# A change to a kernel

A Trainium2 kernel in raw Bass. Each change is traced through the code before it is run; then its result is given, and at the end why.

## The reference

~~~python
import numpy as np
import jax
import jax.numpy as jnp
def _softmax(x, axis=-1):
    return jax.nn.softmax(x, axis=axis)
def _gelu(x):
    return jax.nn.gelu(x, approximate=True)
def _silu(x):
    return jax.nn.silu(x)
def _sigmoid(x):
    return jax.nn.sigmoid(x)
def _layernorm(x, axis=-1, eps=1e-05):
    m = jnp.mean(x, axis=axis, keepdims=True)
    v = jnp.var(x, axis=axis, keepdims=True)
    return (x - m) / jnp.sqrt(v + eps)
def _scatter_add(tgt, idx, src, axis=0):
    return tgt.at[idx].add(src)
def _segment_sum(src, seg, n):
    return jax.ops.segment_sum(src, seg, n)
kernel_name = 'mk_gnn_resnorm_d1_gnn_r8_a44dc2'
def setup_inputs(seed: int=0):
    np.random.seed(seed)
    _w = jnp.asarray
    def _rec_inputs():
        import jax
        import jax.numpy as jnp
        _gk = jax.random.key(seed)
        x = -6.415e-05 + 1 * jax.random.normal(jax.random.fold_in(_gk, 1), (1250, 512), jnp.float32)
        src = jax.random.randint(jax.random.fold_in(_gk, 2), (40000,), 0, 1250, jnp.int32)
        dst = jax.random.randint(jax.random.fold_in(_gk, 3), (40000,), 0, 1250, jnp.int32)
        _o = jnp.argsort(dst, stable=True)
        src = src[_o]
        dst = dst[_o]
        edge_type_32 = jax.random.randint(jax.random.fold_in(_gk, 12), (40000,), 0, 32, jnp.int32)
        edge_weight1 = jax.random.uniform(jax.random.fold_in(_gk, 13), (40000, 1), jnp.float32, 0.0, 0.999996)
        return (x, src, dst, edge_type_32, edge_weight1)
    x, src, dst, edge_type_32, edge_weight1 = _rec_inputs()
    def _L0_gnn_setup():
        import jax, jax.numpy as jnp
        import numpy as np
        N_NODES = 2500
        N_EDGES = 40000
        IN_FEAT = 512
        OUT_FEAT = 512
        NUM_RELS = 32
        NUM_BASES = 8
        key = jax.random.key(seed)
        ks = jax.random.split(key, 8)
        x = jax.random.normal(ks[0], (N_NODES, IN_FEAT), dtype=jnp.float32)
        bases = jax.random.normal(ks[1], (NUM_BASES, IN_FEAT, OUT_FEAT), dtype=jnp.float32) * (1.0 / np.sqrt(IN_FEAT))
        w_comp = jax.random.normal(ks[2], (NUM_RELS, NUM_BASES), dtype=jnp.float32) * (1.0 / np.sqrt(NUM_BASES))
        h_bias = jnp.zeros((OUT_FEAT,), dtype=jnp.float32)
        norm = jax.random.uniform(ks[3], (N_EDGES, 1), dtype=jnp.float32)
        src = jax.random.randint(ks[4], (N_EDGES,), 0, N_NODES, dtype=jnp.int32)
        dst = jax.random.randint(ks[5], (N_EDGES,), 0, N_NODES, dtype=jnp.int32)
        etype = jnp.sort(jax.random.randint(ks[6], (N_EDGES,), 0, NUM_RELS, dtype=jnp.int32))
        return {'x': x, 'bases': bases, 'w_comp': w_comp, 'h_bias': h_bias, 'norm': norm, 'src': src, 'dst': dst, 'etype': etype}
    _L0_gnn_all = _L0_gnn_setup()
    _L0_gnn_in = {k: v for k, v in _L0_gnn_all.items() if k in ('bases', 'w_comp', 'h_bias')}
    del _L0_gnn_all
    return {'x': x, 'src': src, 'dst': dst, 'edge_type_32': edge_type_32, 'edge_weight1': edge_weight1, 'L0_gnn_bases': _L0_gnn_in['bases'], 'L0_gnn_w_comp': _L0_gnn_in['w_comp'], 'L0_gnn_h_bias': _L0_gnn_in['h_bias']}
def reference(x, src, dst, edge_type_32, edge_weight1, L0_gnn_bases, L0_gnn_w_comp, L0_gnn_h_bias):
    import jax
    import jax.numpy as jnp
    def _L0_gnn_ref(x, bases, w_comp, h_bias, norm, src, dst, etype):
        import jax, jax.numpy as jnp
        import numpy as np
        N_NODES = 2500
        N_EDGES = 40000
        IN_FEAT = 512
        OUT_FEAT = 512
        NUM_RELS = 32
        NUM_BASES = 8
        n_nodes = x.shape[0]
        weight = jnp.einsum('rb,bio->rio', w_comp, bases)
        h_rel = jnp.einsum('ni,rio->rno', x, weight)
        msg = h_rel[etype, src] * norm
        out = jax.ops.segment_sum(msg, dst, num_segments=n_nodes)
        out = out + h_bias
        return out
    x = _layernorm(x + _L0_gnn_ref(x, L0_gnn_bases, L0_gnn_w_comp, L0_gnn_h_bias, edge_weight1, src, dst, edge_type_32), axis=-1)
    return x
_drawn_inputs = setup_inputs
def setup_inputs(seed=0):
    import zlib
    import numpy as np
    out = dict(_drawn_inputs(seed))
    spreads = {'L0_gnn_h_bias': (0.0, 0.277)}
    factors = {}
    for name, (base, spread) in spreads.items():
        noise = np.random.default_rng([zlib.crc32(name.encode()), seed]).standard_normal(out[name].shape)
        drawn = base * np.exp(spread * noise) if base else spread * noise
        out[name] = jnp.asarray(drawn.astype(out[name].dtype))
    for name, factor in factors.items():
        out[name] = (out[name] * factor).astype(out[name].dtype)
    return out
~~~

## The kernel

This version passes the check below.

~~~python
from contextlib import ExitStack
import concourse.bass as bass
from concourse import mybir
ALU = mybir.AluOpType
ACT = mybir.ActivationFunctionType
AX_X = mybir.AxisListType.X
F32 = mybir.dt.float32
I32 = mybir.dt.int32
U32 = mybir.dt.uint32
BF16 = mybir.dt.bfloat16
F32R = mybir.dt.float32r
P = 128
EPS = 1e-5
WIN = 8
BLK = P
HALF = BLK // 2
RING = 5 * HALF
SLOTS = 8
LATE = 8
EARLY = 8
PARTS = 4
UNIT = 4
WARM = 0
LAG = 4
SPLIT = 2
GEN = 50
POOL_PLANES = 16
def rgcn_resnorm(nc, x, src, dst, etype, weight, bases, w_comp, h_bias, out):
    N, F = x.shape
    E = src.shape[0]
    R, NB = w_comp.shape
    T = -(-E // P)
    LAST = E - (T - 1) * P
    TC = -(-T // P)
    IC = F // P
    PL = IC * NB
    NBLK = -(-N // BLK)
    TPB = E * BLK // (N * P)
    NPT = BLK // TPB
    UNITS = PL // UNIT
    CUNITS = NB // UNIT
    LOWS = SPLIT * CUNITS
    HEAD = TPB + LATE
    GPB = TPB // SLOTS
    NG = -(-T // SLOTS)
    TAIL = HEAD + (NBLK - 2) * TPB
    Q = P // R
    SB = 4
    BT = SB * Q
    QN = -(-T // Q)
    NSB = -(-QN // SB)
    LATEQ = P * R // (2 * F)
    PRE = 1
    assert E * BLK == TPB * N * P and LAST * 2 == P and NG % 2 == 0 and T == (NG - 1) * SLOTS + 1
    assert HEAD % SLOTS == 0 and PL == TPB and N % GEN == 0 and LATEQ == UNIT
    assert 2 * (NSB - 1) <= HEAD and 2 * SPLIT * NB <= HEAD
    assert NPT * (TPB * 2 - 1 + HEAD - TPB + EARLY) - RING < BLK + NPT * LATE
    with ExitStack() as ctx:
        def sb(name, shape, dt=F32, stack=ctx):
            return stack.enter_context(nc.sbuf_tensor(name, shape, dt))
        def psum(name, shape):
            return ctx.enter_context(nc.psum_tensor(name, shape, F32))
        def sem(name):
            return ctx.enter_context(nc.semaphore(name))
        rows = sb("rows", [P, SLOTS, F])
        sums = sb("sums", [P, PL, RING + WIN])
        hot8 = sb("hot8", [P, 2, SLOTS, WIN])
        win = sb("win", [P, 2, SLOTS, NB, WIN])
        unit_f = sb("unit_f", [P, 2, UNIT, BLK])
        unit_h = sb("unit_h", [P, 2, UNIT, BLK], F32R)
        unit_l = sb("unit_l", [P, 2, UNIT, BLK], F32R)
        xres = sb("xres", [P, F])
        y = sb("y", [P, F])
        stats = sb("stats", [P, 6])
        mv = sb("mv", [P, 2])
        sd = sb("sd", [P, 4])
        bases_h = sb("bases_h", [P, SPLIT * NB, F], F32R)
        bases_l = sb("bases_l", [P, SPLIT * NB, F], F32R)
        bases_f = sb("bases_f", [P, (IC - SPLIT) * NB, F])
        idx = sb("idx", [P, TC * P], U32)
        rel = sb("rel", [P, TC * P])
        dstc = sb("dstc", [P, TC * P])
        wgt = sb("wgt", [P, TC * P])
        coef = sb("coef", [P, NSB * BT, NB])
        idx_s = sb("idx_s", [P, 2, SLOTS], U32)
        pos_row = sb("pos_row", [1, TC * P], I32)
        flag = sb("flag", [1, 1], I32)
        ident = sb("ident", [P, P])
        ones = sb("ones", [P, 1])
        zero = sb("zero", [P, 1])
        eps = sb("eps", [P, 1])
        node_iota = sb("node_iota", [P, GEN])
        part_no = sb("part_no", [P, 1])
        rel_of_part = sb("rel_of_part", [P, Q])
        tile_nodes = sb("tile_nodes", [P, TC])
        bias_all = sb("bias_all", [P, F])
        w_diag = sb("w_diag", [P, Q * NB])
        w_part = sb("w_part", [P, 3, Q * NB], BF16)
        w_rest = sb("w_rest", [P, 2, Q * NB])
        et_b = sb("et_b", [P, TC, P], BF16)
        et_all = sb("et_all", [P, 2, SB, P], BF16)
        et_hot = sb("et_hot", [P, 2, SB, P], BF16)
        base = sb("base", [P, TC])
        top = sb("top", [P, TC])
        chk = sb("chk", [P, 4, TC])
        bad = sb("bad", [P, 1])
        pos = sb("pos", [P, 4, TC])
        rel_f = sb("rel_f", [P, TC, P])
        wgt_t = sb("wgt_t", [P, TC, P])
        dst_f = sb("dst_f", [P, TC, P])
        flat_win = [win[:, g, :, :, :].rearrange("p t b n -> p (t b n)") for g in range(2)]
        flat_unit = unit_f[:, :, :, :].rearrange("p g j n -> p (g j n)")
        def early(flat, at=0):
            return flat[:, at:at + TC * P].rearrange("p (c e) -> p c e", e=P)
        src_f = early(flat_win[0])
        pick = bases_f[:, (IC - SPLIT) * NB - LATEQ:, :].rearrange("p b f -> p (b f)").bitcast(BF16)
        src_i = early(flat_unit).bitcast(I32)
        et_i = early(flat_unit, TC * P).bitcast(I32)
        dst_i = early(flat_win[1]).bitcast(I32)
        gidx = idx_s[:, 0, 0:2]
        gwin = win[:, :, :, :, :].rearrange("p g t b n -> p (g t b n)")[:, 0:NB * GEN].rearrange("p (b n) -> p b n", b=NB)
        gsum = sums[:, :, 0:GEN]
        banks = psum("banks", [P, 8, 512])
        part = banks[:, 0:PARTS, 0:PL * WIN]
        type_ps = banks[:, 4, :]
        coef_bank = banks[:, 5, :]
        out_ps = banks[:, 6, :]
        small_ps = banks[:, 7, :]
        src_in, dst_in, et_in, wgt_in = sem("src_in"), sem("dst_in"), sem("et_in"), sem("wgt_in")
        const_in = sem("const_in")
        basesf_in = sem("basesf_in")
        raw_in = [sem(f"raw_in{i}") for i in range(4)]
        high_ready, low_ready = sem("high_ready"), sem("low_ready")
        consts, pool_c, swept = sem("consts"), sem("pool_c"), sem("swept")
        cleared, prep, chained, picked = sem("cleared"), sem("prep"), sem("chained"), sem("picked")
        transposed, tables = sem("transposed"), sem("tables")
        type_done, type_copied, hot_ready, coef_done, coef_ready = (
            sem("type_done"), sem("type_copied"), sem("hot_ready"), sem("coef_done"), sem("coef_ready"))
        row_in = [sem(f"row_in{s}") for s in range(SLOTS)]
        idx_in = [sem("idx_in0"), sem("idx_in1")]
        flag_ready = sem("flag_ready")
        turns, dve_turns, act_turns = sem("turns"), sem("dve_turns"), sem("act_turns")
        hot8_ready, win_ready, part_ready, part_added = (
            sem("hot8_ready"), sem("win_ready"), sem("part_ready"), sem("part_added"))
        folded, unit_copied, unit_split, unit_free = sem("folded"), sem("unit_copied"), sem("unit_split"), sem("unit_free")
        cleaned = sem("cleaned")
        block_done, evacuated = sem("block_done"), sem("evacuated")
        x_in, out_written = sem("x_in"), sem("out_written")
        norm_v, norm_a = sem("norm_v"), sem("norm_a")
        g_step, g_idx, g_win, g_mm = sem("g_step"), sem("g_idx"), sem("g_win"), sem("g_mm")
        g_row = [sem("g_row0"), sem("g_row1")]
        g_base = [sem(f"g_base{i}") for i in range(4)]
        g_used, g_done = sem("g_used"), sem("g_done")
        g_sum, g_out, g_v, g_a, g_x, g_w = sem("g_sum"), sem("g_out"), sem("g_v"), sem("g_a"), sem("g_x"), sem("g_w")
        TL = T - (TC - 1) * P
        full = (TC - 1) * P * P
        raw = (y[:, :], xres[:, :]) + tuple(unit_f[:, i, :, :].rearrange("p j n -> p (j n)") for i in range(2))
        QUARTERS = (IC - SPLIT) * NB // LATEQ
        def load_quarter(eng, i):
            p = SPLIT * NB + i * LATEQ
            eng.dma_start(bases_f[:, i * LATEQ:(i + 1) * LATEQ, :],
                          bases[p % NB:p % NB + LATEQ, p // NB * P:(p // NB + 1) * P, :].rearrange("b p o -> p b o")).then_inc(basesf_in, 16)
        with nc.Block() as block:
            @block.sync
            def _(sp):
                for n, (a, t, s) in enumerate(((src, src_i, src_in), (dst, dst_i, dst_in), (etype, et_i, et_in),
                                               (weight.rearrange("e o -> (e o)"), wgt_t, wgt_in))):
                    sp.dma_start(t[:, 0:TC - 1, :], a[0:full].rearrange("(c p e) -> p c e", p=P, e=P)).then_inc(s, 16)
                    sp.wait_ge(cleared, n + 1)
                    sp.dma_start(t[0:TL - 1, TC - 1, :], a[full:full + (TL - 1) * P].rearrange("(p e) -> p e", e=P)).then_inc(s, 16)
                    half = a[E - LAST:E].unsqueeze(0)
                    sp.dma_start(t[TL - 1:TL, TC - 1, 0:LAST], half).then_inc(s, 16)
                    if n < 3:
                        sp.dma_start(t[TL - 1:TL, TC - 1, LAST:P], half).then_inc(s, 16)
                sp.wait_ge(cleared, 5)
                for j in range(Q):
                    sp.dma_start(w_diag[R * j:R * j + R, NB * j:NB * j + NB], w_comp).then_inc(const_in, 16)
                sp.dma_start(bias_all[:, :], h_bias.partition_broadcast(P)).then_inc(const_in, 16)
                for i in range(QUARTERS - 1):
                    load_quarter(sp, i)
                sp.wait_ge(flag_ready, 1)
                ok = sp.value_load(flag[0:1, 0:1], min_val=0, max_val=1)
                with sp.If(ok == 1):
                    def stage(g, par, wait):
                        if wait is not None:
                            sp.wait_ge(row_in[SLOTS - 1], wait)
                        sp.dma_start(idx_s[:, par, :], idx[:, bass.ds(g * SLOTS, SLOTS)]).then_inc(idx_in[par], 16)
                    def load_raw(i):
                        if i >= 4:
                            sp.wait_ge(low_ready, i - 3)
                        sp.dma_start(raw[i % 4], bases[i % NB, i // NB * P:(i // NB + 1) * P, :]).then_inc(raw_in[i % 4], 16)
                    for g in range(1, HEAD // SLOTS + 1):
                        stage(g, g % 2, 16 * g - 16 if g >= 2 else None)
                        for i in range(4 * g - 4, min(4 * g, SPLIT * NB)):
                            load_raw(i)
                    with sp.Fori((HEAD // SLOTS + 1) // 2, NG // 2) as h:
                        stage(2 * h, 0, 32 * h - 16)
                        stage(2 * h + 1, 1, 32 * h)
                with sp.Else():
                    with sp.Fori(0, N // GEN) as w:
                        for p in range(SPLIT * NB):
                            sp.wait_ge(g_used, w * (SPLIT * NB) + p + 1)
                            sp.dma_start(rows[:, 4 + p % 4, :], bases[p % NB, p // NB * P:(p // NB + 1) * P, :]).then_inc(g_base[p % 4], 16)
            @block.gpsimd
            def _(pool):
                nc.gpsimd.memset(ident[:, :], 0.0).then_inc(pool_c, 1)
                pool.wait_ge(pool_c, 1)
                nc.gpsimd.affine_select(out=ident[:, :], in_=ident[:, :], compare_op=ALU.not_equal, fill=1.0,
                                        base=0, pattern=[[-1, P]], channel_multiplier=1).then_inc(consts, 1)
                nc.gpsimd.iota(node_iota[:, :], [[1, GEN]], base=0, channel_multiplier=0,
                               allow_small_or_imprecise_dtypes=True).then_inc(consts, 1)
                nc.gpsimd.iota(tile_nodes[:, :], [[NPT * P, TC]], base=0, channel_multiplier=NPT,
                               allow_small_or_imprecise_dtypes=True).then_inc(consts, 1)
                nc.gpsimd.iota(part_no[:, :], [[1, 1]], base=0, channel_multiplier=1,
                               allow_small_or_imprecise_dtypes=True).then_inc(consts, 1)
                nc.gpsimd.memset(sums[:, 0:POOL_PLANES, :], 0.0).then_inc(swept, 1)
                def gather(s, index):
                    return pool.indirect_dma_start(rows[:, s, :], None, x, bass.IndirectOffsetOnAxis(index, 0))
                pool.wait_ge(tables, 1)
                for s in range(SLOTS):
                    gather(s, idx[:, s:s + 1]).then_inc(row_in[s], 16)
                pool.wait_ge(flag_ready, 1)
                ok = pool.value_load(flag[0:1, 0:1], min_val=0, max_val=1)
                with pool.If(ok == 1):
                    def group(par, idx_wait, first_tile, slots=SLOTS):
                        pool.wait_ge(idx_in[par], idx_wait)
                        pool.sem_inc(turns, 1)
                        for s in range(slots):
                            pool.wait_ge(part_ready, first_tile + s - SLOTS + 1)
                            pool.sem_inc(turns, 1)
                            gather(s, idx_s[:, par, s:s + 1]).then_inc(row_in[s], 16)
                    group(1, 16, SLOTS)
                    with pool.Fori(1, NG // 2 - 1) as h:
                        group(0, 16 * h, 2 * SLOTS * h)
                        group(1, 16 * h + 16, 2 * SLOTS * h + SLOTS)
                    h = NG // 2 - 1
                    group(0, 16 * h, 2 * SLOTS * h)
                    group(1, 16 * h + 16, 2 * SLOTS * h + SLOTS, 1)
                with pool.Else():
                    for s in range(SLOTS):
                        pool.wait_ge(row_in[s], 16)
                    def general(i, b):
                        pool.wait_ge(g_idx, i + 1)
                        pool.sem_inc(turns, 1)
                        gather(b, gidx[:, b:b + 1]).then_inc(g_row[b], 16)
                    with pool.Fori(0, N // GEN) as w:
                        with pool.Fori(0, T // 2) as h:
                            general(w * T + 2 * h, 0)
                            general(w * T + 2 * h + 1, 1)
                        general(w * T + T - 1, 0)
            @block.tensor
            def _(pe):
                pe.wait_ge(consts, 1)
                def table(n, a, s, v):
                    pe.wait_ge(s, v)
                    for c in range(TC):
                        m = nc.tensor.transpose(banks[:, n, c * P:(c + 1) * P], a[:, c, :], ident[:, :])
                    m.then_inc(transposed, 1)
                def types(i):
                    pe.wait_ge(hot_ready, 1)
                    pe.wait_ge(picked, 1)
                    if i >= 1:
                        pe.wait_ge(type_copied, i)
                    for q in range(i * SB, min(QN, i * SB + SB)):
                        c, t = q * Q // P, q * Q % P
                        m = nc.tensor.matmul(type_ps[:, (q - i * SB) * P:(q - i * SB + 1) * P],
                                             pick[:, t * R:(t + Q) * R], et_b[:, c, :],
                                             start=True, stop=True)
                    m.then_inc(type_done, 1)
                def coefs(i):
                    if i + 1 < NSB:
                        types(i + 1)
                    pe.wait_ge(hot_ready, i + 2)
                    if i >= 1:
                        pe.wait_ge(coef_ready, i)
                    nq = min(SB, QN - i * SB)
                    for q in range(nq):
                        for w in range(3):
                            m = nc.tensor.matmul(coef_bank[:, q * Q * NB:(q + 1) * Q * NB], et_hot[:, i % 2, q, :],
                                                 w_part[:, w, :], start=(w == 0), stop=(w == 2))
                    m.then_inc(coef_done, 1)
                table(0, src_f, prep, 1)
                table(1, rel_f, prep, 2)
                types(0)
                table(2, wgt_t, wgt_in, 48)
                pe.wait_ge(prep, 3)
                for c in range(TC):
                    nc.tensor.transpose(small_ps[0:1, c * P:(c + 1) * P], pos[:, 3, c:c + 1], ident[:, :])
                nc.tensor.matmul(out_ps[0:1, 0:1], bad[:, 0:1], ones[:, 0:1], start=True, stop=True).then_inc(transposed, 1)
                table(3, dst_f, prep, 3)
                for i in range(PRE):
                    coefs(i)
                pe.wait_ge(tables, 4)
                pe.wait_ge(flag_ready, 1)
                ok = pe.value_load(flag[0:1, 0:1], min_val=0, max_val=1)
                with pe.If(ok == 1):
                    def tile_product(t, s, par, row_wait, win_wait):
                        pe.wait_ge(row_in[s], row_wait)
                        if s == 0:
                            pe.wait_ge(win_ready, win_wait)
                        pe.wait_ge(part_added, t - PARTS + 2 if not isinstance(t, int) or t >= PARTS else 1)
                        for c in range(IC):
                            m = nc.tensor.matmul(part[:, s % PARTS, c * NB * WIN:(c + 1) * NB * WIN],
                                                 rows[:, s, c * P:(c + 1) * P], win[:, par, s, :, :],
                                                 start=True, stop=True)
                        m.then_inc(part_ready, 1)
                    def plane_product(k, p):
                        u, j, b = p // UNIT, p % UNIT, p // UNIT % 2
                        if p == 0:
                            pe.wait_ge(evacuated, k + 1)
                        first, last = p == 0, p == PL - 1
                        if p < SPLIT * NB:
                            if j == 0:
                                pe.wait_ge(unit_split, k * LOWS + u + 1)
                            nc.tensor.matmul(out_ps, unit_h[:, b, j, :], bases_h[:, p, :], start=first, stop=False)
                            nc.tensor.matmul(out_ps, unit_l[:, b, j, :], bases_h[:, p, :], start=False, stop=False)
                            m = nc.tensor.matmul(out_ps, unit_h[:, b, j, :], bases_l[:, p, :], start=False, stop=last)
                        else:
                            if j == 0:
                                pe.wait_ge(unit_copied, k * UNITS + u + 1)
                            m = nc.tensor.matmul(out_ps, unit_f[:, b, j, :], bases_f[:, p - SPLIT * NB, :], start=first, stop=last)
                        if last:
                            m.then_inc(block_done, 1)
                        elif j == UNIT - 1:
                            m.then_inc(unit_free, 1)
                    for t in range(HEAD):
                        g = t // SLOTS
                        tile_product(t, t % SLOTS, g % 2, g * 16 + 16, g + 1)
                        if t % 2 == 0 and t // 2 + PRE < NSB:
                            coefs(t // 2 + PRE)
                        for _ in range(WARM):
                            nc.tensor.matmul(out_ps, pick[:, 0:P], pick[:, 0:F], start=True, stop=True)
                    pe.wait_ge(basesf_in, 16 * QUARTERS)
                    pe.wait_ge(low_ready, SPLIT * NB)
                    with pe.Fori(0, NBLK - 2) as k:
                        for p in range(PL):
                            g = (HEAD + p) // SLOTS
                            tile_product(k * TPB + (HEAD + p), p % SLOTS, g % 2, k * (GPB * 16) + (g * 16 + 16), k * GPB + (g + 1))
                            if p >= LAG:
                                plane_product(k, p - LAG)
                        for p in range(PL - LAG, PL):
                            plane_product(k, p)
                    for p in range(PL + LAG):
                        t = TAIL + p
                        if t < T:
                            g = t // SLOTS
                            tile_product(t, t % SLOTS, g % 2, g * 16 + 16, g + 1)
                        if p >= LAG:
                            plane_product(NBLK - 2, p - LAG)
                    for p in range(PL):
                        plane_product(NBLK - 1, p)
                with pe.Else():
                    for i in range(PRE, NSB):
                        coefs(i)
                    pe.wait_ge(basesf_in, 16 * QUARTERS)
                    with pe.Fori(0, N // GEN) as w:
                        def product(i, b, row_wait, first):
                            pe.wait_ge(g_row[b], row_wait)
                            pe.wait_ge(g_win, i + 1)
                            for c in range(IC):
                                m = nc.tensor.matmul(banks[:, c, 0:NB * GEN], rows[:, b, c * P:(c + 1) * P],
                                                     gwin[:, :, :], start=first, stop=False, skip_group_check=True)
                            m.then_inc(g_mm, 1)
                        pe.wait_ge(g_sum, w + 1)
                        product(w * T, 0, 16 * (T // 2 + 1) * w + 16, True)
                        product(w * T + 1, 1, 16 * (T // 2) * w + 16, False)
                        with pe.Fori(1, T // 2) as h:
                            product(w * T + 2 * h, 0, 16 * (T // 2 + 1) * w + 16 * h + 16, False)
                            product(w * T + 2 * h + 1, 1, 16 * (T // 2) * w + 16 * h + 16, False)
                        product(w * T + T - 1, 0, 16 * (T // 2 + 1) * w + 16 * (T // 2 + 1), False)
                        pe.wait_ge(g_sum, w + 2)
                        pe.wait_ge(g_out, w + 1)
                        for p in range(PL):
                            if p < SPLIT * NB:
                                pe.wait_ge(g_base[p % 4], 16 * (SPLIT * NB // 4) * w + 16 * (p // 4) + 16)
                                right = rows[:, 4 + p % 4, :]
                            else:
                                right = bases_f[:, p - SPLIT * NB, :]
                            m = nc.tensor.matmul(out_ps[0:GEN, :], gsum[:, p, :], right, start=(p == 0), stop=(p == PL - 1))
                            if p < SPLIT * NB:
                                m.then_inc(g_used, 1)
                        m.then_inc(g_done, 1)
            @block.vector
            def _(dve):
                v = nc.vector
                n_chain = [0]
                def chain(ins):
                    n_chain[0] += 1
                    ins.then_inc(chained, 1)
                    dve.wait_ge(chained, n_chain[0])
                v.memset(zero[:, :], 0.0).then_inc(swept, 1)
                for a in (src_i, dst_i, et_i):
                    v.memset(a[:, TC - 1, :], 0).then_inc(cleared, 1)
                v.memset(wgt_t[:, TC - 1, :], 0.0).then_inc(cleared, 1)
                v.memset(w_diag[:, :], 0.0).then_inc(cleared, 1)
                v.memset(ones[:, :], 1.0)
                v.memset(eps[:, :], EPS)
                dve.wait_ge(src_in, 64)
                v.tensor_copy(src_f, src_i[:, :, :]).then_inc(prep, 1)
                dve.wait_ge(consts, 4)
                for j in range(1, Q):
                    r = v.tensor_scalar(rel_of_part[:, j:j + 1], part_no[:, :], float(R * j), float(-R), ALU.is_ge, ALU.mult)
                chain(r)
                dve.wait_ge(transposed, 1)
                v.tensor_copy(idx[:, :], banks[:, 0, 0:TC * P]).then_inc(tables, 1)
                chain(v.tensor_tensor(rel_of_part[:, 0:1], part_no[:, :], rel_of_part[:, 1:2], ALU.add))
                for j in range(2, Q):
                    chain(v.tensor_tensor(rel_of_part[:, 0:1], rel_of_part[:, 0:1], rel_of_part[:, j:j + 1], ALU.add))
                dve.wait_ge(dst_in, 64)
                chain(v.tensor_copy(dst_f[:, :, :], dst_i[:, :, :]))
                v.tensor_reduce(base[:, :], dst_f[:, :, :], AX_X, ALU.min)
                chain(v.tensor_reduce(top[:, :], dst_f[:, :, :], AX_X, ALU.max))
                v.tensor_tensor(rel_f[:, :, :], dst_f[:, :, :], base[:, :].unsqueeze(2).to_broadcast([P, TC, P]),
                                ALU.subtract).then_inc(prep, 1)
                dve.wait_ge(et_in, 64)
                v.tensor_copy(et_b[:, :, :], et_i[:, :, :]).then_inc(hot_ready, 1)
                v.tensor_tensor(chk[:, 0, :], top[:, :], base[:, :], ALU.subtract)
                v.tensor_tensor(chk[:, 1, :], tile_nodes[:, :], base[:, :], ALU.subtract)
                chain(v.tensor_tensor(chk[:, 2, :], top[:, :], tile_nodes[:, :], ALU.subtract))
                v.tensor_scalar(chk[:, 0, :], chk[:, 0, :], float(WIN), None, ALU.is_ge)
                v.tensor_scalar(chk[:, 1, :], chk[:, 1, :], float(NPT * LATE), None, ALU.is_gt)
                v.tensor_scalar(chk[:, 2, :], chk[:, 2, :], float(NPT * EARLY), None, ALU.is_gt)
                for m in range(1, 4):
                    r = v.tensor_scalar(pos[:, m - 1, :], base[:, :], float(m * RING), float(-RING), ALU.is_ge, ALU.mult)
                chain(r)
                v.tensor_tensor(chk[:, 0, :], chk[:, 0, :], chk[:, 1, :], ALU.add)
                v.tensor_tensor(pos[:, 0, :], pos[:, 0, :], pos[:, 1, :], ALU.add)
                chain(v.tensor_tensor(pos[:, 2, :], pos[:, 2, :], base[:, :], ALU.add))
                v.tensor_tensor(pos[:, 3, :], pos[:, 0, :], pos[:, 2, :], ALU.add)
                chain(v.tensor_tensor(chk[:, 3, :], chk[:, 0, :], chk[:, 2, :], ALU.add))
                chain(v.tensor_reduce(bad[:, :], chk[:, 3, 0:TC - 1], AX_X, ALU.add))
                v.tensor_tensor(bad[0:TL, :], bad[0:TL, :], chk[0:TL, 3, TC - 1:TC], ALU.add).then_inc(prep, 1)
                dve.wait_ge(const_in, 16 * (Q + 1))
                chain(v.tensor_copy(w_part[:, 0, :], w_diag[:, :]))
                chain(v.tensor_tensor(w_rest[:, 0, :], w_diag[:, :], w_part[:, 0, :], ALU.subtract))
                chain(v.tensor_copy(w_part[:, 1, :], w_rest[:, 0, :]))
                chain(v.tensor_tensor(w_rest[:, 1, :], w_rest[:, 0, :], w_part[:, 1, :], ALU.subtract))
                chain(v.tensor_copy(w_part[:, 2, :], w_rest[:, 1, :]))
                dve.wait_ge(transposed, 4)
                v.tensor_copy(pos_row[:, :], small_ps[0:1, 0:TC * P]).then_inc(chained, 1)
                n_chain[0] += 1
                v.tensor_scalar(flag[:, :], out_ps[0:1, 0:1], 0.0, None, ALU.is_equal).then_inc(flag_ready, 1)
                v.tensor_copy(rel[:, :], banks[:, 1, 0:TC * P]).then_inc(tables, 1)
                v.tensor_copy(wgt[:, :], banks[:, 2, 0:TC * P]).then_inc(tables, 1)
                def hot(i):
                    nq = min(SB, QN - i * SB)
                    dve.wait_ge(type_copied, i + 1)
                    if i >= 2:
                        dve.wait_ge(coef_done, i - 1)
                    v.tensor_scalar(et_hot[:, i % 2, 0:nq, :], et_all[:, i % 2, 0:nq, :], rel_of_part[:, 0:1], None,
                                    ALU.is_equal).then_inc(hot_ready, 1)
                def coefs(i):
                    nt = min(BT, QN * Q - i * BT)
                    dve.wait_ge(coef_done, i + 1)
                    v.tensor_tensor(coef[:, i * BT:i * BT + nt, :], coef_bank[:, 0:nt * NB].rearrange("p (t b) -> p t b", b=NB),
                                    wgt[:, i * BT:i * BT + nt].unsqueeze(2).to_broadcast([P, nt, NB]), ALU.mult).then_inc(coef_ready, 1)
                dve.wait_ge(tables, 3)
                hot(0)
                for i in range(PRE):
                    hot(i + 1)
                    coefs(i)
                dve.wait_ge(transposed, 5)
                v.tensor_copy(dstc[:, :], banks[:, 3, 0:TC * P]).then_inc(tables, 1)
                dve.wait_ge(coef_ready, PRE)
                dve.wait_ge(swept, 3)
                ok = dve.value_load(flag[0:1, 0:1], min_val=0, max_val=1)
                with dve.If(ok == 1):
                    at = [dve.alloc_register(f"at{s}") for s in range(SLOTS)]
                    def window(g, par, n=SLOTS):
                        if not isinstance(g, int) or g >= 2:
                            dve.wait_ge(part_ready, g * SLOTS - SLOTS)
                        v.tensor_tensor(hot8[:, par, 0:n, :], rel[:, bass.ds(g * SLOTS, n)].unsqueeze(2).to_broadcast([P, n, WIN]),
                                        node_iota[:, 0:WIN].unsqueeze(1).to_broadcast([P, n, WIN]), ALU.is_equal).then_inc(hot8_ready, 1)
                        dve.wait_ge(hot8_ready, g + 1)
                        v.tensor_tensor(win[:, par, 0:n, :, :],
                                        coef[:, bass.ds(g * SLOTS, n), :].unsqueeze(3).to_broadcast([P, n, NB, WIN]),
                                        hot8[:, par, 0:n, :].unsqueeze(2).to_broadcast([P, n, NB, WIN]), ALU.mult).then_inc(win_ready, 1)
                    def positions(t, n=SLOTS):
                        dve.load(at[0:n], pos_row[0:1, bass.ds(t, n)])
                        return [dve.snap(r, min_val=0, max_val=RING - 1) for r in at[0:n]]
                    def add_part(t, s, where):
                        dve.wait_ge(part_ready, t + 1)
                        dve.wait_ge(part_added, t + 1)
                        ring = sums[:, :, bass.ds(where[s % SLOTS], WIN)]
                        v.tensor_tensor(ring, ring, part[:, s % PARTS, :].rearrange("p (c n) -> p c n", n=WIN),
                                        ALU.add).then_inc(part_added, 1)
                    def fold(k, done):
                        if not isinstance(k, int) or k >= 1:
                            dve.wait_ge(cleaned, UNITS * k)
                        dve.wait_ge(part_added, done + 1)
                        v.tensor_tensor(sums[:, :, 0:WIN], sums[:, :, 0:WIN], sums[:, :, RING:RING + WIN],
                                        ALU.add).then_inc(folded, 1)
                        dve.wait_ge(folded, 2 * k + 1)
                        v.memset(sums[:, :, RING:RING + WIN], 0.0).then_inc(folded, 1)
                    def split(k, u):
                        dve.wait_ge(unit_copied, k * UNITS + u + 1)
                        for i in range(2):
                            n = slice(i * HALF, (i + 1) * HALF)
                            r = v.tensor_tensor(unit_l[:, u % 2, :, n],
                                                sums[:, u * UNIT:(u + 1) * UNIT, bass.ds((k * BLK + i * HALF) % RING, HALF)],
                                                unit_h[:, u % 2, :, n].bitcast(F32), ALU.subtract)
                        r.then_inc(unit_split, 1)
                    def evacuate(k, n):
                        dve.wait_ge(block_done, k + 2)
                        dve.wait_ge(x_in, 16 * k + 16)
                        if not isinstance(k, int) or k >= 1:
                            dve.wait_ge(out_written, 16 * k)
                        v.tensor_tensor(y[0:n, :], out_ps[0:n, :], xres[0:n, :], ALU.add).then_inc(evacuated, 1)
                    def norm(k, n, i):
                        if i == 0:
                            dve.wait_ge(evacuated, k + 2)
                            v.tensor_tensor(y[0:n, :], y[0:n, :], bias_all[0:n, :], ALU.add).then_inc(norm_v, 1)
                        if i == 1:
                            dve.wait_ge(norm_v, 5 * k + 1)
                            v.bn_stats(stats[0:n, :], y[0:n, :]).then_inc(norm_v, 1)
                            dve.wait_ge(norm_v, 5 * k + 2)
                            dve.sem_inc(dve_turns, 1)
                            v.bn_aggr(mv[0:n, :], stats[0:n, :]).then_inc(norm_v, 1)
                        if i == 2:
                            dve.wait_ge(norm_a, 2 * k + 1)
                            v.reciprocal(sd[0:n, 1:2], sd[0:n, 0:1]).then_inc(norm_v, 1)
                            dve.wait_ge(norm_v, 5 * k + 4)
                            v.tensor_scalar(sd[0:n, 2:3], mv[0:n, 0:1], sd[0:n, 1:2], -1.0, ALU.mult, ALU.mult).then_inc(norm_v, 1)
                    def bases_low(i):
                        dve.wait_ge(high_ready, i + 1)
                        v.tensor_tensor(bases_l[:, i, :], raw[i % 4], bases_h[:, i, :].bitcast(F32), ALU.subtract).then_inc(low_ready, 1)
                    window(0, 0)
                    for t in range(HEAD):
                        if t % SLOTS == 0:
                            where = positions(t)
                        add_part(t, t, where)
                        if t % SLOTS == 1:
                            g = t // SLOTS + 1
                            if g % 2 == 0:
                                dve.wait_ge(coef_ready, g * SLOTS // BT + 1)
                            window(g, g % 2)
                        i = t // 2 + PRE
                        if t % 2 == 0 and i < NSB:
                            coefs(i)
                        if t % 2 == 1 and i + 1 < NSB:
                            hot(i + 1)
                        if t % 2 == 1 and t // 2 < SPLIT * NB:
                            bases_low(t // 2)
                    dve.wait_ge(coef_ready, NSB)
                    def step(k, p, where, last=T):
                        t = k * TPB + (HEAD + p)
                        if not isinstance(t, int) or t < last:
                            g = k * GPB + (HEAD + p) // SLOTS
                            if p % SLOTS == 0:
                                where = positions(t, min(SLOTS, last - t) if isinstance(t, int) else SLOTS)
                            add_part(t, p, where)
                            if p % SLOTS == 1:
                                window(g + 1, ((HEAD + p) // SLOTS + 1) % 2,
                                       min(SLOTS, last - (g + 1) * SLOTS) if isinstance(g, int) else SLOTS)
                        if p % UNIT == 1 and p // UNIT < LOWS:
                            split(k, p // UNIT)
                        return where
                    def opening(k, where):
                        for p in range(SLOTS):
                            where = step(k, p, where)
                            if not (isinstance(k, int) and k == 0) and 2 <= p < 5:
                                norm(k - 1, BLK, p - 2)
                        return where
                    fold(0, HEAD)
                    opening(0, where)
                    with dve.Fori(0, NBLK - 2) as k:
                        for p in range(SLOTS, TPB):
                            where = step(k, p, where)
                        fold(k + 1, k * TPB + (HEAD + TPB))
                        evacuate(k, BLK)
                        opening(k + 1, where)
                    for p in range(SLOTS, TPB):
                        where = step(NBLK - 2, p, where)
                        if TAIL + p == T - 1:
                            closing = p
                    fold(NBLK - 1, T)
                    evacuate(NBLK - 2, BLK)
                    for u in range(LOWS):
                        split(NBLK - 1, u)
                        if u < 3:
                            norm(NBLK - 2, BLK, u)
                    n = N - (NBLK - 1) * BLK
                    evacuate(NBLK - 1, n)
                    for i in range(3):
                        norm(NBLK - 1, n, i)
                with dve.Else():
                    for i in range(PRE, NSB):
                        if i + 1 < NSB:
                            hot(i + 1)
                        coefs(i)
                    dve.wait_ge(coef_ready, NSB)
                    dve.wait_ge(tables, 4)
                    gr = slice(0, GEN)
                    dve.sem_inc(g_sum, 1)
                    with dve.Fori(0, N // GEN) as w:
                        with dve.Fori(0, T) as t:
                            dve.wait_ge(g_step, w * T + t + 1)
                            v.scalar_tensor_tensor(
                                gwin, node_iota[:, :].unsqueeze(1).to_broadcast([P, NB, GEN]),
                                dstc[:, bass.ds(t, 1)],
                                coef[:, bass.ds(t, 1), :].rearrange("p o b -> p (o b)").unsqueeze(2).to_broadcast([P, NB, GEN]),
                                ALU.is_equal, ALU.mult).then_inc(g_win, 1)
                        dve.wait_ge(g_mm, w * T + T)
                        for c in range(IC):
                            v.tensor_copy(gsum[:, c * NB:(c + 1) * NB, :], banks[:, c, 0:NB * GEN].rearrange("p (b n) -> p b n", b=NB))
                        v.tensor_scalar(dstc[:, :], dstc[:, :], float(-GEN), None, ALU.add).then_inc(g_sum, 1)
                        dve.wait_ge(g_sum, w + 2)
                        dve.sem_inc(g_out, 1)
                        dve.wait_ge(g_done, w + 1)
                        dve.wait_ge(g_x, 16 * w + 16)
                        v.tensor_tensor(y[gr, :], out_ps[gr, :], xres[gr, :], ALU.add).then_inc(g_v, 1)
                        dve.wait_ge(g_v, 6 * w + 1)
                        v.tensor_tensor(y[gr, :], y[gr, :], bias_all[gr, :], ALU.add).then_inc(g_v, 1)
                        dve.wait_ge(g_v, 6 * w + 2)
                        v.bn_stats(stats[gr, :], y[gr, :]).then_inc(g_v, 1)
                        dve.wait_ge(g_v, 6 * w + 3)
                        dve.sem_inc(dve_turns, 1)
                        v.bn_aggr(mv[gr, :], stats[gr, :]).then_inc(g_v, 1)
                        dve.wait_ge(g_a, 2 * w + 1)
                        v.reciprocal(sd[gr, 1:2], sd[gr, 0:1]).then_inc(g_v, 1)
                        dve.wait_ge(g_v, 6 * w + 5)
                        v.tensor_scalar(sd[gr, 2:3], mv[gr, 0:1], sd[gr, 1:2], -1.0, ALU.mult, ALU.mult).then_inc(g_v, 1)
                        dve.wait_ge(g_w, 16 * w + 16)
            @block.scalar
            def _(act):
                a = nc.scalar
                act.wait_ge(consts, 1)
                a.activation(pick.rearrange("p (t r) -> p t r", r=R), ident[:, :].unsqueeze(2).to_broadcast([P, P, R]),
                             ACT.Copy).then_inc(picked, 1)
                act.wait_ge(swept, 2)
                a.activation(sums[:, POOL_PLANES:PL, :], zero[:, 0:1].unsqueeze(2).to_broadcast([P, PL - POOL_PLANES, RING + WIN]),
                             ACT.Copy).then_inc(swept, 1)
                def types(i):
                    nq = min(SB, QN - i * SB)
                    act.wait_ge(type_done, i + 1)
                    if i >= 2:
                        act.wait_ge(hot_ready, i)
                    a.activation(et_all[:, i % 2, 0:nq, :], type_ps[:, 0:nq * P].rearrange("p (q e) -> p q e", e=P), ACT.Copy).then_inc(type_copied, 1)
                for i in range(PRE + 1):
                    types(i)
                def load_rest():
                    act.wait_ge(type_done, NSB)
                    load_quarter(act, QUARTERS - 1)
                act.wait_ge(flag_ready, 1)
                ok = act.value_load(flag[0:1, 0:1], min_val=0, max_val=1)
                with act.If(ok == 1):
                    act.sem_inc(unit_free, 1)
                    act.sem_inc(block_done, 1)
                    act.sem_inc(evacuated, 1)
                    act.sem_inc(part_added, 1)
                    def high(i):
                        act.wait_ge(raw_in[i % 4], 16 * (i // 4) + 16)
                        a.activation(bases_h[:, i, :], raw[i % 4], ACT.Copy).then_inc(high_ready, 1)
                    for i in range(max(NSB - PRE - 1, SPLIT * NB)):
                        if i + PRE + 1 < NSB:
                            types(i + PRE + 1)
                        if i < SPLIT * NB:
                            high(i)
                    load_rest()
                    def unit(k, u):
                        if u == 0:
                            act.wait_ge(folded, 2 * k + 2)
                            act.wait_ge(unit_free, k * (UNITS - 1) + 1)
                        elif u == 1:
                            act.wait_ge(block_done, k + 1)
                        else:
                            act.wait_ge(unit_free, k * (UNITS - 1) + u)
                        act.sem_inc(act_turns, 1)
                        to = unit_h if u < LOWS else unit_f
                        planes = [sums[:, u * UNIT:(u + 1) * UNIT, bass.ds((k * BLK + i * HALF) % RING, HALF)] for i in range(2)]
                        for i in range(2):
                            r = a.activation(to[:, u % 2, :, i * HALF:(i + 1) * HALF], planes[i], ACT.Copy)
                        r.then_inc(unit_copied, 1)
                        if u < LOWS:
                            act.wait_ge(unit_split, k * LOWS + u + 1)
                        else:
                            act.wait_ge(unit_copied, k * UNITS + u + 1)
                        act.sem_inc(act_turns, 1)
                        for i in range(2):
                            r = a.activation(planes[i], zero[:, 0:1].unsqueeze(2).to_broadcast([P, UNIT, HALF]), ACT.Copy)
                        r.then_inc(cleaned, 1)
                    def load_x(k, rows_x, n):
                        act.wait_ge(evacuated, k + 1)
                        act.dma_start(xres[0:n, :], rows_x).then_inc(x_in, 16)
                    def deviation(k, n):
                        act.wait_ge(norm_v, 5 * k + 3)
                        a.activation(sd[0:n, 0:1], mv[0:n, 1:2], ACT.Sqrt, bias=eps[0:n, 0:1]).then_inc(norm_a, 1)
                    def finish(k, n, out_k):
                        act.wait_ge(norm_v, 5 * k + 5)
                        a.activation(y[0:n, :], y[0:n, :], ACT.Identity, bias=sd[0:n, 2:3],
                                     scale=sd[0:n, 1:2]).then_inc(norm_a, 1)
                        act.wait_ge(norm_a, 2 * k + 2)
                        act.dma_start(out_k, y[0:n, :]).then_inc(out_written, 16)
                    act.wait_ge(low_ready, SPLIT * NB)
                    load_x(0, x[0:BLK, :], BLK)
                    unit(0, 0)
                    unit(0, 1)
                    with act.Fori(0, NBLK - 2) as k:
                        for u in range(2, UNITS):
                            unit(k, u)
                        load_x(k + 1, x[bass.ds(k * BLK + BLK, BLK), :], BLK)
                        unit(k + 1, 0)
                        deviation(k, BLK)
                        unit(k + 1, 1)
                        finish(k, BLK, out[bass.ds(k * BLK, BLK), :])
                    k = NBLK - 2
                    n = N - (NBLK - 1) * BLK
                    for u in range(2, UNITS):
                        unit(k, u)
                    load_x(k + 1, x[k * BLK + BLK:N, :], n)
                    unit(k + 1, 0)
                    unit(k + 1, 1)
                    deviation(k, BLK)
                    unit(k + 1, 2)
                    finish(k, BLK, out[k * BLK:k * BLK + BLK, :])
                    for u in range(3, UNITS):
                        unit(k + 1, u)
                    deviation(k + 1, n)
                    finish(k + 1, n, out[k * BLK + BLK:N, :])
                    act.wait_ge(out_written, 16 * NBLK)
                with act.Else():
                    for i in range(PRE + 1, NSB):
                        types(i)
                    load_rest()
                    gr = slice(0, GEN)
                    for s in range(SLOTS):
                        act.wait_ge(row_in[s], 16)
                    for p in range(4):
                        act.sem_inc(g_used, 1)
                    with act.Fori(0, N // GEN) as w:
                        act.dma_start(xres[gr, :], x[bass.ds(w * GEN, GEN), :]).then_inc(g_x, 16)
                        def step(i, t, b):
                            a.copy(gidx[:, b:b + 1], idx[:, bass.ds(t, 1)]).then_inc(g_idx, 1)
                            act.sem_inc(g_step, 1)
                            act.wait_ge(g_mm, i + 1)
                        with act.Fori(0, T // 2) as h:
                            step(w * T + 2 * h, 2 * h, 0)
                            step(w * T + 2 * h + 1, 2 * h + 1, 1)
                        step(w * T + T - 1, T - 1, 0)
                        act.wait_ge(g_v, 6 * w + 4)
                        a.activation(sd[gr, 0:1], mv[gr, 1:2], ACT.Sqrt, bias=eps[gr, 0:1]).then_inc(g_a, 1)
                        act.wait_ge(g_v, 6 * w + 6)
                        a.activation(y[gr, :], y[gr, :], ACT.Identity, bias=sd[gr, 2:3], scale=sd[gr, 1:2]).then_inc(g_a, 1)
                        act.wait_ge(g_a, 2 * w + 2)
                        act.dma_start(out[bass.ds(w * GEN, GEN), :], y[gr, :]).then_inc(g_w, 16)
                        act.wait_ge(g_w, 16 * w + 16)
_INS = ["x", "src", "dst", "edge_type_32", "edge_weight1", "L0_gnn_bases", "L0_gnn_w_comp", "L0_gnn_h_bias"]
def kernel(**inputs):
    import numpy as np
    import concourse.bacc as bacc
    from concourse import mybir
    from concourse.bass_utils import run_bass_kernel_spmd
    nc = bacc.Bacc("TRN2", target_bir_lowering=False, num_devices=1)
    arrays, args = {}, []
    for name in _INS:
        a = np.ascontiguousarray(inputs[name])
        arrays[f"in_{name}"] = a
        args.append(nc.dram_tensor(f"in_{name}", a.shape, mybir.dt.from_np(a.dtype), kind="ExternalInput").ap())
    args.append(nc.dram_tensor("out", inputs["x"].shape, mybir.dt.float32, kind="ExternalOutput").ap())
    rgcn_resnorm(nc, *args)
    r = run_bass_kernel_spmd(nc, [arrays], core_ids=[0])
    return r.results[0]["out"]
~~~

## The check

Each version is built for the chip and then run in the instruction-level simulator with its race detector on. The run must end, and the outputs must be finite and agree with the reference within bounds. A version can fail by a data race, a semaphore race, a deadlock, NaN or inf, wrong values, a read of memory that it has not written, or a refusal by the build. The simulator fills memory that was never written with NaN and refuses most reads of bytes that still belong to an earlier tile.

## Change 1, to the kernel above

~~~diff
--- before.py
+++ after.py
@@ -20,7 +20,7 @@
 EARLY = 8
 PARTS = 4
 UNIT = 4
-WARM = 0
+WARM = 1
 LAG = 4
 SPLIT = 2
 GEN = 50
~~~

### Trace

1. There is one hunk: `WARM = 0` becomes `WARM = 1`. The body of `for _ in range(WARM)` in the HEAD loop of the tensor queue now runs once per tile: `nc.tensor.matmul(out_ps, pick[:, 0:P], pick[:, 0:F], start=True, stop=True)`. It writes PSUM bank 6 and reads `pick`, which aliases the tail of `bases_f`. No semaphore, tag or buffer size changes.

2. Sizes: N=1250, E=40000, F=512, R=32 and NB=8 give T=313, TPB=32, HEAD=40, IC=4, PL=32, Q=4, SB=4, QN=79, NSB=20, PRE=1, LATEQ=4, QUARTERS=4. There are 40 added matmuls, t=0 to 39.

3. Are the operands legal? `pick` is planes 12 to 15 of `bases_f`, 4*512 fp32 = 8192 bytes per partition, viewed as 4096 bf16. The left operand is [128,128], the right is [128,512], and both are bf16 in SBUF. The output is [128,512] fp32, exactly one 2 KiB bank, which the Trainium skill's PSUM page gives as the limit for one matmul. This closes as legal.

4. Who writes `pick` before the first added read? The scalar engine's activation writes it with `.then_inc(picked, 1)`, and `types(0)` on the tensor queue does `pe.wait_ge(picked, 1)` before the If. The first read at t=0 therefore finds written values, zeros and ones.

5. Does writing bank 6 disturb anyone? Before the If, the vector engine reads `out_ps[0:1, 0:1]` to form `flag`, with `.then_inc(flag_ready, 1)`. The tensor queue waits `flag_ready` for 1 before the branch, so that read is over at t=0. The next reader of bank 6 is `evacuate(0, BLK)`, which waits `block_done` for 2, one from the scalar engine and one from the last plane of block 0. Plane 0 of that block has `start=first`, which overwrites the bank. The leftover product never reaches an output, and the bank is safe. `coef_bank`, `type_ps` and `part` are banks 5, 4 and 0 to 3, so no bank is shared with them.

6. Does the added matmul wait or signal? It has neither a wait nor a `then_inc`. No semaphore count changes, so it adds no deadlock cycle and no ambiguous wait.

7. Who writes `pick` again? `load_rest()` on the scalar queue does `act.wait_ge(type_done, NSB)` and then `load_quarter(act, QUARTERS - 1)`. With i=3 the destination is `bases_f[:, 12:16, :]`, precisely the bytes of `pick`. The guard is `type_done` at 20, meaning that the last `types` read of `pick` has completed. Before the change, those were the last reads.

8. Which trip issues the twentieth `types`? `types(0)` comes after the first two tables, and `coefs(0)` issues `types(1)`. In the loop, even t calls `coefs(t // 2 + 1)`, which issues `types(t // 2 + 2)`. At t=0 that is `types(2)`; at t=16, `types(10)`; at t=34, `coefs(18)` issues `types(19)`, raising `type_done` to 20. At t=36, `coefs(19)` issues no more.

9. Which added reads follow that increment? The matmul at t=34 comes after `coefs(18)`, so it follows `types(19)` in program order, as do those of t=35 to 39: six reads of `pick`. The reads at t=0 to 33 come before the increment. The Trainium skill's tensor-engine page says matmuls complete in program order, so those earlier reads are covered by `type_done`.

10. Does something else hold the DMA behind those six? The scalar loop runs max(18, 16) = 18 trips. Its last, i=17, does `types(19)`, waiting `type_done` for 20, then `load_rest()` immediately asks for the same 20. Its other waits, `raw_in` in `high(i)` and `hot_ready` in `types`, are not increments made by any added matmul. The DMA can start while the tensor queue is still in trips 34 to 39.

11. Does something hold those reads before the DMA or after it? `pe.wait_ge(basesf_in, 16 * QUARTERS)` is after the whole loop. Inside, trips wait on `row_in`, `win_ready` and `part_added`, and in `coefs` on `hot_ready`, `coef_ready` and, through `types`, `picked` and `type_copied`, none raised after or because of this DMA. There is no order either way between reads of `pick[:, 0:512]` (its first 1024 bytes) and a DMA write of plane 12, whose 2048 bytes cover them.

12. The other branch has no added matmul. Ranking: the only fault found is the unordered SBUF overlap in trips 34 to 39, and it exists on every schedule of the fast branch. Reinterpreted fp32 bits could produce strange values in bank 6, but step 5 shows they are overwritten. The forecast is a data race on `pick` / `bases_f`.

Verdict before the run: it fails with a data race (chance of passing: 4 in 100).

### Result

The version produced NaN or inf.

~~~text
NonfiniteError: bases_f has 25 nan elements, 0.152587890625%
~~~

## Trying a fix

Steps 7 to 11 found it: 25 NaN at 0.152587890625% is 25 of 16384, the 128 by 128 `pick[:, 0:P]`, with fp32 bases read as bf16. The warm-up needs operands nobody rewrites; `et_b` qualifies, whereas delaying `load_quarter` would stall the tensor queue at `basesf_in`.

~~~diff
--- before.py
+++ after.py
@@ -330,5 +330,5 @@
                             coefs(t // 2 + PRE)
                         for _ in range(WARM):
-                            nc.tensor.matmul(out_ps, pick[:, 0:P], pick[:, 0:F], start=True, stop=True)
+                            nc.tensor.matmul(out_ps[:, 0:TC * P], et_b[:, 0, :], et_b[:, :, :], start=True, stop=True)
                     pe.wait_ge(basesf_in, 16 * QUARTERS)
                     pe.wait_ge(low_ready, SPLIT * NB)
~~~

`et_b` is written once, in full, before `hot_ready` reaches 1, which `types(0)` already awaits, and nothing aliases it. Its values are finite edge types or cleared zeros. The moving operand has 384 columns instead of 512, and bank 6 is still overwritten by plane 0. No count or space changes. The small remaining risk is the three-dimensional moving pattern, already used for `win`, or a fault that the NaN stop hid. Chance of passing: 93 in 100.

The patched version passed the check.

The run confirms that reading `et_b` removes the NaN and leaves nothing that the check refuses; the patched version was not run on a chip. The patch cures the fault, since no added product touches `pick` any more. It gives up 128 of the 512 columns of each added product. A semaphore raised by the last added product and awaited before `load_rest()` in the fast branch is another place to mend.

## Why change 1 failed

The deciding rule comes from the code: the count that `load_rest()` awaits on `type_done` must cover the last read of `pick`. Before the change it did, since `types(19)` was that read.

On a chip likely only the checker objects (not run): plane 0 with `start=first` overwrites all of bank 6, as the Trainium skill's PSUM page states for `first_mm`, before `evacuate` reads it. The DMA's data in `bases_f` is untouched by the reads.

The trace in hindsight. Steps 7 to 11 reach the cause, and their counts hold. Step 12 went wrong in its forecast of the message. It noted that "Reinterpreted fp32 bits could produce strange values in bank 6" and set this aside because "step 5 shows they are overwritten". That assumed that only values reaching the output count, and that the race detector would speak before any value check.

The check lists NaN or inf among its failures, and the message names an operand, not an output. The operand itself was therefore the place to look. Half of the bf16 values of `pick[:, 0:P]` become low halves of fp32 weights, whose bits are nearly random, and about one in 256 of those has an all-ones exponent. A NaN was nearly certain once the refill had landed. That arithmetic needs only the `.bitcast(BF16)` in `pick` and `load_quarter`. Step 5 itself stands: the leftover product is overwritten.

To carry over. When an added read touches a buffer that a later DMA refills under another dtype, check that the refill's semaphore covers the new last read, and work out what the refilled bytes are in the reader's dtype, since NaN in an operand whose product is discarded also fails this check.
